# A change to a kernel

A Trainium2 kernel in Tile. Each change is traced through the code before it is run; then its result is given, and at the end why.

## The inputs

From the reference program:

~~~python
kernel_name = 'mk_recurrent_d1_jaxref_r4_cca3bb'
_drawn_inputs = setup_inputs
def setup_inputs(seed: int=0):
    np.random.seed(seed)
    _w = jnp.asarray
    def _L0_attn_setup():
        import jax, jax.numpy as jnp
        import numpy as np
        BATCH, SEQ, D_MODEL, N_HEADS, D_HEAD = (2, 512, 512, 16, 128)
        ATTN_SCALE = np.sqrt(D_HEAD).astype(np.float32)
        IGNORE = jnp.float32(-100000.0)
        key = jax.random.key(seed)
        ks = jax.random.split(key, 5)
        init = 1.0 / np.sqrt(D_MODEL)
        return {'x': jax.random.normal(ks[0], (BATCH, SEQ, D_MODEL), jnp.float32), 'W_Q': jax.random.normal(ks[1], (N_HEADS, D_MODEL, D_HEAD), jnp.float32) * init, 'W_K': jax.random.normal(ks[2], (N_HEADS, D_MODEL, D_HEAD), jnp.float32) * init, 'W_V': jax.random.normal(ks[3], (N_HEADS, D_MODEL, D_HEAD), jnp.float32) * init, 'W_O': jax.random.normal(ks[4], (N_HEADS, D_HEAD, D_MODEL), jnp.float32) * init, 'b_Q': jnp.zeros((N_HEADS, D_HEAD), jnp.float32), 'b_K': jnp.zeros((N_HEADS, D_HEAD), jnp.float32), 'b_V': jnp.zeros((N_HEADS, D_HEAD), jnp.float32), 'b_O': jnp.zeros((D_MODEL,), jnp.float32)}
    _L0_attn_in = _L0_attn_setup()
    def _L0_ffn_setup():
        import jax, jax.numpy as jnp
        import numpy as np
        HIDDEN = 512
        INTER = 1408
        B, S = (2, 512)
        def _ternary(key, shape):
            return jax.random.randint(key, shape, -1, 2).astype(jnp.float32)
        key = jax.random.key(seed)
        ks = jax.random.split(key, 7)
        x = jax.random.normal(ks[0], (B, S, HIDDEN), dtype=jnp.float32)
        gate_w = _ternary(ks[1], (INTER, HIDDEN))
        up_w = _ternary(ks[2], (INTER, HIDDEN))
        down_w = _ternary(ks[3], (HIDDEN, INTER))
        gate_s = jax.random.uniform(ks[4], (INTER,), minval=0.01, maxval=0.1, dtype=jnp.float32)
        up_s = jax.random.uniform(ks[5], (INTER,), minval=0.01, maxval=0.1, dtype=jnp.float32)
        down_s = jax.random.uniform(ks[6], (HIDDEN,), minval=0.01, maxval=0.1, dtype=jnp.float32)
        return {'x': x, 'gate_w': gate_w, 'up_w': up_w, 'down_w': down_w, 'gate_s': gate_s, 'up_s': up_s, 'down_s': down_s}
    _L0_ffn_in = _L0_ffn_setup()
    _d = {'L0_attn_x': _L0_attn_in['x'], 'L0_attn_W_Q': _L0_attn_in['W_Q'], 'L0_attn_W_K': _L0_attn_in['W_K'], 'L0_attn_W_V': _L0_attn_in['W_V'], 'L0_attn_W_O': _L0_attn_in['W_O'], 'L0_attn_b_Q': _L0_attn_in['b_Q'], 'L0_attn_b_K': _L0_attn_in['b_K'], 'L0_attn_b_V': _L0_attn_in['b_V'], 'L0_attn_b_O': _L0_attn_in['b_O'], 'L0_ffn_gate_w': _L0_ffn_in['gate_w'], 'L0_ffn_up_w': _L0_ffn_in['up_w'], 'L0_ffn_down_w': _L0_ffn_in['down_w'], 'L0_ffn_gate_s': _L0_ffn_in['gate_s'], 'L0_ffn_up_s': _L0_ffn_in['up_s'], 'L0_ffn_down_s': _L0_ffn_in['down_s']}
    _x0 = _d['L0_attn_x']
    _d['L0_attn_x'] = jax.random.normal(jax.random.fold_in(jax.random.key(seed), 1), (4, 512, 512), dtype=_x0.dtype)
    del _x0
    return _d
def setup_inputs(seed=0):
    import zlib
    import numpy as np
    out = dict(_drawn_inputs(seed))
    spreads = {'L0_attn_b_Q': (0.0, 0.315),
     'L0_attn_b_K': (0.0, 0.8),
     'L0_attn_b_V': (0.0, 0.1),
     'L0_attn_b_O': (0.0, 0.1)}
    factors = {}
    for name, (base, spread) in spreads.items():
        noise = np.random.default_rng([zlib.crc32(name.encode()), seed]).standard_normal(out[name].shape)
        drawn = base * np.exp(spread * noise) if base else spread * noise
        out[name] = jnp.asarray(drawn.astype(out[name].dtype))
    for name, factor in factors.items():
        out[name] = (out[name] * factor).astype(out[name].dtype)
    return out
~~~

## The kernel

This version passes the check below.

~~~python
import math
from contextlib import ExitStack
import concourse.bass as bass
import concourse.tile as tile
from concourse import mybir
from concourse.bass import ts
from concourse.masks import make_causal_mask, make_identity
from concourse._compat import with_exitstack
F32 = mybir.dt.float32
F32R = mybir.dt.float32r
I32 = mybir.dt.int32
AF = mybir.ActivationFunctionType
ALU = mybir.AluOpType
AX = mybir.AxisListType
PSUM = bass.MemoryType.PSUM
P = 128
HG = 2
IGNORE = -100000.0
EPS = 1e-5
BIG = 3.0e38
WARM = 24
LOW_BITS = (1 << 12) - 1
class Split:
    def __init__(self, hi, lo):
        self.hi, self.lo = hi, lo
    def __getitem__(self, at):
        return Split(self.hi[at], self.lo[at])
    @property
    def hi32(self):
        return self.hi.bitcast(F32)
@with_exitstack
def kernel_body(
    ctx: ExitStack,
    tc: tile.TileContext,
    x: bass.AP,
    w_q: bass.AP,
    w_k: bass.AP,
    w_v: bass.AP,
    w_o: bass.AP,
    consts: bass.AP,
    b_o: bass.AP,
    gate_w: bass.AP,
    up_w: bass.AP,
    down_w: bass.AP,
    down_s: bass.AP,
    out: bass.AP,
):
    nc = tc.nc
    B, S, D = x.shape
    H, E = w_o.shape[0], w_o.shape[1]
    NF = gate_w.shape[0]
    ND = D // P
    NT = S // P
    NG = H // HG
    SCALE = 1.0 / math.sqrt(E)
    const = ctx.enter_context(tc.tile_pool(name="const", bufs=1))
    keep = ctx.enter_context(tc.tile_pool(name="keep", bufs=1))
    dram = ctx.enter_context(tc.tile_pool(name="dram", bufs=1, space=bass.MemoryType.DRAM))
    xnT = [
        Split(
            keep.tile([P, ND, S], F32R, name=f"xh{b}", tag=f"xh{b}"),
            keep.tile([P, ND, S], F32R, name=f"xl{b}", tag=f"xl{b}"),
        )
        for b in range(B)
    ]
    acc_d = [
        [dram.tile([P, D], F32, name=f"acc{b}_{t}", tag=f"acc{b}_{t}") for t in range(NT)]
        for b in range(B)
    ]
    def mm3(ps, a, b, first, last):
        nc.tensor.matmul(ps, a.hi, b.lo, start=first, stop=False)
        nc.tensor.matmul(ps, a.hi, b.hi, start=False, stop=False)
        nc.tensor.matmul(ps, a.lo, b.hi, start=False, stop=last)
    with ExitStack() as at:
        lnp = at.enter_context(tc.tile_pool(name="lnp", bufs=NT))
        small = at.enter_context(tc.tile_pool(name="small", bufs=8))
        rawp = at.enter_context(tc.tile_pool(name="rawp", bufs=4))
        wqkp = at.enter_context(tc.tile_pool(name="wqkp", bufs=2))
        wvop = at.enter_context(tc.tile_pool(name="wvop", bufs=1))
        qkp = at.enter_context(tc.tile_pool(name="qkp", bufs=1))
        vp = at.enter_context(tc.tile_pool(name="vp", bufs=2 * NT))
        pp = at.enter_context(tc.tile_pool(name="pp", bufs=1))
        zp = at.enter_context(tc.tile_pool(name="zp", bufs=HG + 1))
        ap = at.enter_context(tc.tile_pool(name="ap", bufs=4))
        ps_st = at.enter_context(tc.tile_pool(name="ps_st", bufs=3, space=PSUM))
        ps_mm = at.enter_context(tc.tile_pool(name="ps_mm", bufs=5, space=PSUM))
        x_in = {}
        def load_x(b, t):
            xt = lnp.tile([P, D], F32, name="xt", tag="xt")
            nc.sync.dma_start(out=xt, in_=x[b, ts(t, P), :])
            x_in[b, t] = xt
        ident = const.tile([P, P], F32, name="ident")
        mask = const.tile([P, S], F32, name="mask")
        eps = const.tile([P, 1], F32, name="eps")
        def load_const(src, shape, name):
            t = const.tile(shape, F32, name=name)
            nc.gpsimd.dma_start(out=t, in_=src)
            return t
        load_on = [nc.sync]
        def stage(src, name):
            r = rawp.tile([P, D], F32, name=name, tag="raw")
            load_on[0].dma_start(out=r, in_=src)
            return r
        def split_w(dst, raw):
            nc.scalar.copy(dst.hi, raw)
            nc.gpsimd.tensor_tensor(dst.lo, raw, dst.hi32, ALU.subtract)
        def flat(s):
            return Split(s.hi.rearrange("p c e -> p (c e)"), s.lo.rearrange("p c e -> p (c e)"))
        def weight(pool, shape, name, tag):
            return Split(
                pool.tile(shape, F32R, name=name + "h", tag=tag + "h"),
                pool.tile(shape, F32R, name=name + "l", tag=tag + "l"),
            )
        wq, wk, wv, wo = {}, {}, {}, {}
        pending = []
        def split_pending(n):
            for due, dst, raw in [p for p in pending if p[0] <= n]:
                split_w(dst, raw)
            pending[:] = [p for p in pending if p[0] > n]
        def prepare(due, dst, src, name):
            pending.append((due, dst, stage(src, name)))
        def prepare_qk(h, due, due_k=None):
            for d, src, n, when in ((wq, w_q, "wq", due), (wk, w_k, "wk", due_k or due)):
                d[h] = weight(wqkp, [P, ND, E], f"{n}{h}", n)
                prepare(when, flat(d[h]), src[h].rearrange("p c e -> p (c e)"), f"{n}r{h}")
        def prepare_v(g, due):
            wv[g] = weight(wvop, [P, ND, HG * E], f"wv{g}", "wv")
            half = ND // 2
            for i in range(2):
                c = slice(i * half, (i + 1) * half)
                src = w_v[g][:, c, :].rearrange("p c e -> p (c e)")
                prepare(due, flat(wv[g][:, c, :]), src, f"wvr{g}_{i}")
        def prepare_o(g, due):
            wo[g] = weight(wvop, [P, HG, D], f"wo{g}", "wo")
            for i in range(HG):
                prepare(due, wo[g][:, i, :], w_o[g * HG + i], f"wor{g}_{i}")
        xn_of, lo_of = {}, {}
        mv_of, ln_of = {}, {}
        def ln_stats(b, tt):
            mv = small.tile([P, len(tt), 2], F32, name="mv")
            for k, t in enumerate(tt):
                st = small.tile([P, 6], F32, name="st")
                nc.vector.bn_stats(out=st, in_=x_in[b, t])
                nc.vector.bn_aggr(out=mv[:, k, :], in_=st)
            mv_of[b, tuple(tt)] = mv
        def ln_sd(b, tt):
            mv = mv_of.pop((b, tuple(tt)))
            sd = small.tile([P, len(tt)], F32, name="sd")
            nc.scalar.activation(sd, mv[:, :, 1], AF.Sqrt, bias=eps)
            for k, t in enumerate(tt):
                ln_of[b, t] = mv[:, k, :], sd[:, k : k + 1]
        def table(func):
            nc.scalar.activation(small.tile([P, 1], F32, name="junk"), eps, func)
        def warm_up():
            junk = ps_st.tile([P, NT, P], F32, name="warm", tag="st")
            for k in range(WARM):
                nc.tensor.transpose(junk[:, k % NT, :], ident, ident)
        def ln_normalize(b, t):
            xt = x_in.pop((b, t))
            mv, sd = ln_of.pop((b, t))
            rstd = small.tile([P, 1], F32, name="rstd")
            nc.vector.reciprocal(rstd, sd)
            xn = lnp.tile([P, D], F32, name="xn")
            nc.vector.tensor_scalar(xn, xt, mv[:, 0:1], rstd, ALU.subtract, ALU.mult)
            xn_of[b, t] = xn
        def ln_transpose(b, t):
            xn = xn_of.pop((b, t))
            pool, tag = ((ps_st, "st"), (ps_mm, "mm"))[t % 2]
            tr = pool.tile([P, ND, P], F32, name="tr", tag=tag)
            for c in range(ND):
                nc.tensor.transpose(tr[:, c, :], xn[:, ts(c, P)], ident)
            to = xnT[b][:, :, ts(t, P)]
            nc.scalar.copy(to.hi, tr)
            lo_of[b, t] = lambda: nc.vector.tensor_tensor(to.lo, tr, to.hi32, ALU.subtract)
        def ln_low(b, t):
            lo_of.pop((b, t))()
        v_of = {}
        def project_v(g, b, t):
            ps = ps_mm.tile([P, HG * E], F32, name="psv", tag="mm")
            for c in range(ND):
                mm3(ps, xnT[b][:, c, ts(t, P)], wv[g][:, c, :], c == 0, c == ND - 1)
            v = weight(vp, [P, HG * E], f"v{g}_{b}_{t}", "v")
            nc.scalar.copy(v.hi, ps)
            nc.vector.tensor_tensor(v.lo, ps, v.hi32, ALU.subtract)
            v_of.setdefault((g, b), []).append(v)
        def project(b, h, w, bias, name, parts=1):
            ps = ps_mm.tile([P, S], F32, name="ps" + name, tag="mm")
            both = qkp.tile([P, 2, S], F32R, name=name, tag=name)
            q = Split(both[:, 0, :], both[:, 1, :])
            q.both = both
            for k in range(parts):
                at_ = ts(k, S // parts)
                for c in range(ND):
                    mm3(ps[:, at_], w[:, c, :], xnT[b][:, c, at_], c == 0, c == ND - 1)
                yield
                nc.scalar.activation(
                    q.hi[:, at_], ps[:, at_], AF.Identity, bias=bias[:, h : h + 1]
                )
                nc.vector.scalar_tensor_tensor(
                    q.lo[:, at_], ps[:, at_], bias[:, h : h + 1], q.hi32[:, at_],
                    ALU.add, ALU.subtract,
                )
            yield q
        PACK = ((3,), (2,), (1, 0))
        Q = 32
        NQ = P // Q
        NS = NT * (NT + 1) // 2
        row = [t * (t + 1) // 2 * P for t in range(NT)]
        slot = [j * NT - j * (j - 1) // 2 for j in range(NT)]
        def softmax(qT, kT):
            p = pp.tile([P, NS * P], F32, name="p", tag="p")
            of = [p[:, row[t] : row[t] + (t + 1) * P] for t in range(NT)]
            nmax = {}
            for pack in PACK:
                sc = ps_st.tile([P, S], F32, name="sc", tag="st")
                at_ = 0
                where = {}
                for t in pack:
                    n = (t + 1) * P
                    where[t] = sc[:, at_ : at_ + n]
                    if t > 0:
                        mm3(where[t], qT[:, ts(t, P)], kT[:, :n], True, True)
                    at_ += n
                if 0 in pack:
                    two = sc[:, at_ - P : at_ + P]
                    nc.tensor.matmul(two, qT.hi[:, :P], kT.both[:, :, :P], start=True, stop=False)
                    nc.tensor.matmul(where[0], qT.lo[:, :P], kT.hi[:, :P], start=False, stop=True)
                for t in pack:
                    n = (t + 1) * P
                    add = mask[:, S - n :]
                    if t == 0:
                        add = small.tile([P, P], F32, name="add", bufs=1)
                        nc.vector.tensor_tensor(add, two[:, P:], mask[:, S - P :], ALU.add)
                    nmax[t] = small.tile([P, 1], F32, name="nmax", bufs=8)
                    nc.vector.tensor_tensor_reduce(
                        out=of[t],
                        in0=where[t],
                        in1=add,
                        scale=-SCALE,
                        scalar=BIG,
                        op0=ALU.add,
                        op1=ALU.min,
                        accum_out=nmax[t],
                    )
            for pack in PACK:
                for t in pack:
                    tot = small.tile([P, 1], F32, name="tot", bufs=8)
                    rtot = small.tile([P, 1], F32, name="rtot", bufs=8)
                    nc.scalar.activation(
                        of[t], of[t], AF.Exp, bias=nmax[t], scale=-1.0, accum_out=tot
                    )
                    nc.vector.reciprocal(rtot, tot)
                    nc.gpsimd.tensor_scalar(of[t], of[t], rtot, 1.0, ALU.mult, ALU.mult)
            return of
        def turn_p(of):
            sq = pp.tile([P, NQ, NS, Q], F32, name="sq", tag="sq")
            for pack in PACK:
                for t in pack:
                    for j in range(0, t + 1, 2):
                        n = min(2, t + 1 - j)
                        s0 = slot[j] + t - j
                        step = slot[j + 1] + t - j - 1 - s0 if n > 1 else 1
                        src = of[t][:, j * P : (j + n) * P]
                        dst = sq[:, :, s0 : s0 + (n - 1) * step + 1 : step, :]
                        nc.vector.transpose(
                            dst.rearrange("p a s i -> p s a i"),
                            src.rearrange("p (s a i) -> p s a i", s=n, i=Q),
                        )
            by_query = dram.tile([NQ, Q, NQ, NS * Q], F32, name="turn", tag="turn", bufs=2)
            nc.sync.dma_start(
                out=by_query.rearrange("b j a s -> (b j) (a s)"),
                in_=sq.rearrange("p a s i -> p (a s i)"),
            )
            raw = pp.tile([P, NQ, NS * Q], F32, name="ptr", tag="ptr", bufs=2)
            for a in range(NQ):
                nc.sync.dma_start(
                    out=raw[ts(a, Q)], in_=by_query[:, :, a, :].rearrange("b j s -> j b s")
                )
            return raw
        def split_p(raw):
            pt = weight(pp, [P, NS, P], "pt", "pt")
            half = NQ // 2
            for k in range(0, NQ, half):
                src = raw[:, k : k + half].rearrange("p b (s i) -> p b s i", i=Q)
                def dst(part):
                    return part[:, :, k * Q : (k + half) * Q].rearrange(
                        "p s (b i) -> p b s i", i=Q
                    )
                nc.scalar.copy(dst(pt.hi), src)
                nc.vector.tensor_tensor(dst(pt.lo), src, dst(pt.hi32), ALU.subtract)
            return pt
        def transpose_p(of):
            pt = weight(pp, [P, NS, P], "pt", "pt")
            pairs = [(j, t) for j in range(NT) for t in range(j, NT)]
            for s0 in range(0, NS, NT):
                n = min(NT, NS - s0)
                tr = ps_st.tile([P, n, P], F32, name="trp", tag="st")
                for k in range(n):
                    j, t = pairs[s0 + k]
                    nc.tensor.transpose(tr[:, k, :], of[t][:, ts(j, P)], ident)
                to = pt[:, s0 : s0 + n, :]
                nc.scalar.copy(to.hi, tr)
                nc.vector.tensor_tensor(to.lo, tr, to.hi32, ALU.subtract)
            return pt
        def attend(h, pt, vs):
            z = ps_mm.tile([P, NT, P], F32, name="z", tag="mm")
            for j in range(NT):
                c = slice(slot[j], slot[j] + NT - j)
                mm3(z[:, j:, :], vs[j][:, ts(h % HG, E)], pt[:, c, :], j == 0, j == NT - 1)
            zT = weight(zp, [P, NT, P], f"z{h}", "z")
            bias = bv_sb[:, h : h + 1]
            nc.scalar.activation(zT.hi, z, AF.Identity, bias=bias)
            nc.vector.scalar_tensor_tensor(zT.lo, z, bias, zT.hi32, ALU.add, ALU.subtract)
            return zT
        acc_in = {}
        def load_acc(g, b, t, a=None):
            if g > 0:
                if a is None:
                    a = ap.tile([P, D], F32, name="a", tag="a")
                nc.scalar.dma_start(out=a, in_=acc_d[b][t])
                acc_in[b, t] = a
        def project_out(g, b, t, zTs):
            ps = ps_mm.tile([P, D], F32, name="pso", tag="mm")
            for i in range(HG):
                mm3(ps, zTs[i][:, t, :], wo[g][:, i, :], i == 0, i == HG - 1)
            if g == 0:
                a = ap.tile([P, D], F32, name="a", tag="a")
                nc.vector.tensor_tensor(a, ps, bo_bc, ALU.add)
            else:
                a = acc_in.pop((b, t))
                nc.vector.tensor_tensor(a, ps, a, ALU.add)
            nc.sync.dma_start(out=acc_d[b][t], in_=a)
        def small_const():
            t = const.tile([P, 3 * H + 2 * NF], F32, name="consts")
            nc.scalar.dma_start(out=t, in_=consts)
            parts, at_ = [], 0
            for n in (H, H, H, NF, NF):
                parts.append(t[:, at_ : at_ + n])
                at_ += n
            return parts
        n_ffn = 3 * NF
        bits = const.tile([P, D], I32, name="bits")
        looks, looking = list(range(n_ffn)), []
        def load_look():
            if looks:
                k = looks.pop(0)
                src = (gate_w, up_w, down_w)[k % 3][k // 3]
                if k % 3 < 2:
                    src = src.rearrange("p c i -> p (c i)")
                raw = lnp.tile([P, D], F32, name=f"look{k}", tag="xt")
                nc.scalar.dma_start(out=raw, in_=src)
                looking.append(raw)
        def look():
            if looking:
                raw = looking.pop(0)
                nc.vector.tensor_tensor(bits, bits, raw.bitcast(I32), ALU.bitwise_or)
        def low_bits():
            nc.vector.tensor_single_scalar(bits, bits, LOW_BITS, ALU.bitwise_and)
            low = const.tile([P, 1], F32, name="low")
            nc.vector.tensor_reduce(low, bits, AX.X, ALU.max)
            return low
        def any_of(low):
            tot = ps_mm.tile([1, 1], F32, name="lows", tag="mm")
            nc.tensor.matmul(tot, low, ones, start=True, stop=True)
            got = const.tile([1, 1], I32, name="inexact")
            nc.vector.tensor_copy(got, tot)
            return got
        with tc.manual_schedule():
            nc.gpsimd.memset(eps, EPS)
            for t in range(NT):
                load_x(0, t)
            prepare_qk(0, -4, -3)
            prepare_v(0, -2)
            bq_sb, bk_sb, bv_sb, gs_sb, us_sb = small_const()
            table(AF.Sqrt)
            make_identity(nc, ident)
            warm_up()
            nc.gpsimd.memset(bits, 0)
            ones = const.tile([P, 1], F32, name="ones")
            nc.gpsimd.memset(ones, 1.0)
            nc.gpsimd.memset(mask, 0.0)
            make_causal_mask(nc, mask[:, S - P :], mask_val=IGNORE / SCALE)
            ln_stats(0, [0])
            ln_sd(0, [0])
            ln_stats(0, [1])
            ln_sd(0, [1])
            ln_normalize(0, 0)
            split_pending(-4)
            ln_transpose(0, 0)
            ln_stats(0, [2])
            ln_sd(0, [2])
            ln_normalize(0, 1)
            ln_low(0, 0)
            split_pending(-3)
            ln_transpose(0, 1)
            ln_low(0, 1)
            q_of = project(0, 0, wq[0], bq_sb, "q", 2)
            k_of = project(0, 0, wk[0], bk_sb, "k", 2)
            next(q_of)
            split_pending(-2)
            prepare_qk(1, -1)
            ln_stats(0, [3])
            ln_sd(0, [3])
            ln_normalize(0, 2)
            ln_transpose(0, 2)
            ln_normalize(0, 3)
            ln_low(0, 2)
            ln_transpose(0, 3)
            next(k_of)
            ln_low(0, 3)
            next(q_of)
            next(k_of)
            split_pending(-1)
            table(AF.Exp)
            qT = next(q_of)
            kT = next(k_of)
            for t in range(NT):
                load_x(1, t)
            bo_bc = load_const(b_o.broadcast_to([P, D]), [P, D], "bo_bc")
            ds_bc = load_const(down_s.broadcast_to([P, D]), [P, D], "ds_bc")
            project_v(0, 0, 0)
            load_on[0] = nc.scalar
            heads = [(g, b, i) for g in range(NG) for b in range(B) for i in range(HG)]
            zs = {}
            inexact, before, raw = None, None, None
            def attend_last(before, pt):
                g, b, i = before
                zs.setdefault((g, b), []).append(attend(g * HG + i, pt, v_of[g, b]))
            for n, (g, b, i) in enumerate(heads):
                h = g * HG + i
                nxt = heads[n + 1] if n + 1 < len(heads) else None
                gb = g * B + b
                prev = divmod(gb - 1, B) if gb > 0 else None
                ln_next = g == 0 and i == 0 and b + 1 < B
                ln_b = None
                if g == 0 and (b, i) == (0, 0):
                    ln_b = 1
                if g == 0 and i == HG - 1 and b + 2 < B:
                    ln_b = b + 2
                def fill(ks):
                    for t in ks:
                        if i == 0 and not (n == 0 and t == 0):
                            project_v(g, b, t)
                        if i == HG - 1 and prev is not None:
                            project_out(*prev, t, zs[prev])
                if n == 1:
                    pt = split_p(raw)
                of = softmax(qT, kT)
                split_pending(n)
                look()
                half = NT // 2 if nxt is not None else NT - 1
                fill(range(0, half))
                if prev is not None:
                    cut = NT // 2 if n + HG < len(heads) else NT - 1
                    for t in range(cut) if i == 0 else range(cut, NT):
                        load_acc(*prev, t)
                if nxt is None:
                    for k, tag in enumerate(("wvh", "wvl")):
                        two = wvop.tile([P, 2, D], F32, name=f"a_last{k}", tag=tag)
                        for t in range(2):
                            load_acc(g, b, 2 * k + t, two[:, t, :])
                per_g = B * HG
                if (b, i) == (0, HG - 1):
                    prepare_o(g, n + 1)
                if g + 1 < NG:
                    if (b, i) == (1, HG - 1):
                        prepare_qk((g + 1) * HG, (g + 1) * per_g - 2)
                    if (b, i) == (2, HG - 1):
                        prepare_v(g + 1, (g + 1) * per_g - 1)
                    if (b, i) == (B - 1, 0):
                        prepare_qk((g + 1) * HG + 1, (g + 1) * per_g - 1)
                if g > 0:
                    load_look()
                if nxt is not None:
                    raw_next = turn_p(of)
                if n > 1:
                    pt = split_p(raw)
                if nxt is not None:
                    if ln_b is not None and n != 1:
                        ln_stats(ln_b, range(NT))
                    nh = nxt[0] * HG + nxt[2]
                    *_, qT = project(nxt[1], nh, wq[nh], bq_sb, "q")
                    if n == 0:
                        ln_sd(ln_b, range(NT))
                        table(AF.Exp)
                    if ln_next:
                        for t in range(NT):
                            ln_normalize(b + 1, t)
                if nxt is not None:
                    *_, kT = project(nxt[1], nh, wk[nh], bk_sb, "k")
                    raw = raw_next
                if before is not None:
                    attend_last(before, pt)
                if n == 1:
                    ln_stats(ln_b, range(NT))
                if ln_b is not None and n > 0:
                    ln_sd(ln_b, range(NT))
                    table(AF.Exp)
                if ln_next:
                    fill(range(half, NT))
                    for t in range(NT):
                        ln_transpose(b + 1, t)
                        ln_low(b + 1, t)
                    if b + 2 < B:
                        for t in range(NT):
                            load_x(b + 2, t)
                if nxt is None:
                    pt = transpose_p(of)
                if not ln_next:
                    fill(range(half, NT))
                before = g, b, i
                if n == len(heads) - 4:
                    assert not looks and not looking
                    low = low_bits()
                if n == len(heads) - 3:
                    inexact = any_of(low)
            last = (NG - 1, B - 1)
            zs[last].append(attend(H - 1, pt, v_of[last]))
            for t in range(NT):
                project_out(*last, t, zs[last])
    def ffn(exact):
        with ExitStack() as ff:
            fraw = None if exact else ff.enter_context(tc.tile_pool(name="fraw", bufs=2))
            fw = ff.enter_context(tc.tile_pool(name="fw", bufs=6 if exact else 2))
            wdp = ff.enter_context(tc.tile_pool(name="wdp", bufs=1))
            hp = ff.enter_context(tc.tile_pool(name="hp", bufs=NF + 1))
            fp = ff.enter_context(tc.tile_pool(name="fp", bufs=2))
            fa = ff.enter_context(tc.tile_pool(name="fa", bufs=NT if exact else 2))
            ps_g = ff.enter_context(tc.tile_pool(name="ps_g", bufs=2, space=PSUM))
            ps_d = ff.enter_context(tc.tile_pool(name="ps_d", bufs=2, space=PSUM))
            def fsplit(pool, shape, name, tag):
                return Split(
                    pool.tile(shape, F32R, name=name + "h", tag=tag + "h"),
                    pool.tile(shape, F32R, name=name + "l", tag=tag + "l"),
                )
            def fweight(pool, src, name, tag):
                hi = pool.tile([P, D], F32R, name=name + "h", tag=tag + "h")
                if exact:
                    nc.gpsimd.dma_start(out=hi, in_=src)
                    return Split(hi, None)
                lo = pool.tile([P, D], F32R, name=name + "l", tag=tag + "l")
                raw = fraw.tile([P, D], F32, name="r" + name, tag="fraw")
                nc.sync.dma_start(out=raw, in_=src)
                nc.scalar.copy(hi, raw)
                nc.vector.tensor_tensor(lo, raw, hi.bitcast(F32), ALU.subtract)
                return Split(hi, lo)
            def mm(ps, acts, w, weights_stay, first, last):
                pairs = [(acts.lo, w.hi), (acts.hi, w.hi)]
                if not exact:
                    pairs.append((acts.hi, w.lo))
                for k, (a, b) in enumerate(pairs):
                    l, r = (b, a) if weights_stay else (a, b)
                    nc.tensor.matmul(
                        ps, l, r, start=first and k == 0, stop=last and k == len(pairs) - 1
                    )
            wd, hid = {}, {}
            def gate_up(b, f):
                ps = {}
                ws = {}
                for n, src in (("g", gate_w), ("u", up_w)):
                    ws[n] = fweight(fw, src[f].rearrange("p c i -> p (c i)"), f"w{n}{f}", "w" + n)
                if b == 0 and f >= NF // 2:
                    for k in range(2 * (f - NF // 2), min(NF, 2 * (f - NF // 2 + 1))):
                        wd[k] = fweight(wdp, down_w[k], f"wd{k}", f"wd{k}")
                for n in "gu":
                    ps[n] = ps_g.tile([P, S], F32, name="p" + n, tag="p" + n)
                    w = Split(ws[n].hi.rearrange("p (c i) -> p c i", i=P),
                              None if exact else ws[n].lo.rearrange("p (c i) -> p c i", i=P))
                    for c in range(ND):
                        mm(ps[n], xnT[b][:, c, :],
                           Split(w.hi[:, c, :], None if exact else w.lo[:, c, :]),
                           True, c == 0, c == ND - 1)
                sg = fp.tile([P, S], F32, name="sg")
                nc.scalar.activation(sg, ps["g"], AF.Silu, scale=gs_sb[:, f : f + 1])
                hd = fp.tile([P, S], F32, name="hd")
                nc.vector.scalar_tensor_tensor(
                    hd, ps["u"], us_sb[:, f : f + 1], sg, ALU.mult, ALU.mult
                )
                s = fsplit(hp, [P, S], f"h{f}", "h")
                nc.scalar.copy(s.hi, hd)
                nc.vector.tensor_tensor(s.lo, hd, s.hi32, ALU.subtract)
                hid.setdefault(b, []).append(s)
            tail_in = {}
            def load_tail(b, tt):
                for t in tt:
                    a = fa.tile([P, D], F32, name="fa")
                    nc.sync.dma_start(out=a, in_=acc_d[b][t])
                    xt = fa.tile([P, D], F32, name="fx")
                    nc.sync.dma_start(out=xt, in_=x[b, ts(t, P), :])
                    tail_in[b, t] = a, xt
            def down(b, t, parts=1):
                if not exact:
                    load_tail(b, [t])
                a, xt = tail_in.pop((b, t))
                o = fp.tile([P, D], F32, name="o")
                for k in range(parts):
                    c = ts(k, D // parts)
                    pd = ps_d.tile([P, D // parts], F32, name="pd")
                    for f in range(NF):
                        w = Split(wd[f].hi[:, c], None if exact else wd[f].lo[:, c])
                        mm(pd, hid[b][f][:, ts(t, P)], w, False, f == 0, f == NF - 1)
                    nc.vector.tensor_tensor(o[:, c], pd, ds_bc[:, c], ALU.mult)
                    nc.scalar.activation(o[:, c], o[:, c], AF.Silu)
                    nc.vector.tensor_tensor(o[:, c], o[:, c], a[:, c], ALU.mult)
                    nc.vector.tensor_tensor(o[:, c], o[:, c], xt[:, c], ALU.add)
                    nc.sync.dma_start(out=out[b, ts(t, P), c], in_=o[:, c])
            with tc.manual_schedule():
                for b in range(B):
                    for f in range(NF):
                        gate_up(b, f)
                        if f == 0 and b > 0:
                            for t in range(NT):
                                down(b - 1, t)
                    if exact:
                        load_tail(b, range(NT))
                for t in range(NT):
                    down(B - 1, t, 2 if t == NT - 1 else 1)
    flag = nc.values_load(inexact, min_val=0, max_val=P * LOW_BITS)
    with tc.If(flag == 0) as cond:
        ffn(True)
    with cond.Else():
        ffn(False)
def kernel(**inputs):
    import numpy as np
    import concourse.bacc as bacc
    from concourse.bass_utils import run_bass_kernel_spmd
    a = {k: np.asarray(v) for k, v in inputs.items()}
    x = a["L0_attn_x"]
    H, D, E = a["L0_attn_W_Q"].shape
    F = a["L0_ffn_gate_w"].shape[0]
    ND, NF = D // P, F // P
    def by_head(w):
        return w.reshape(H, ND, P, E).transpose(0, 2, 1, 3)
    def by_chunk(w):
        return w.reshape(NF, P, ND, P).transpose(0, 3, 2, 1)
    laid = {
        "x": x,
        "w_q": by_head(a["L0_attn_W_Q"]),
        "w_k": by_head(a["L0_attn_W_K"]),
        "w_v": a["L0_attn_W_V"]
        .reshape(H // HG, HG, ND, P, E)
        .transpose(0, 3, 2, 1, 4)
        .reshape(H // HG, P, ND, HG * E),
        "w_o": a["L0_attn_W_O"],
        "consts": np.concatenate(
            [
                a["L0_attn_b_Q"].T,
                a["L0_attn_b_K"].T,
                a["L0_attn_b_V"].T,
                a["L0_ffn_gate_s"].reshape(NF, P).T,
                a["L0_ffn_up_s"].reshape(NF, P).T,
            ],
            axis=1,
        ),
        "b_o": a["L0_attn_b_O"].reshape(1, D),
        "gate_w": by_chunk(a["L0_ffn_gate_w"]),
        "up_w": by_chunk(a["L0_ffn_up_w"]),
        "down_w": a["L0_ffn_down_w"].T.reshape(NF, P, D),
        "down_s": a["L0_ffn_down_s"].reshape(1, D),
    }
    nc = bacc.Bacc("TRN2", target_bir_lowering=False, num_devices=1)
    arrays, args = {}, []
    for name, v in laid.items():
        v = np.ascontiguousarray(v)
        arrays[f"in_{name}"] = v
        args.append(
            nc.dram_tensor(f"in_{name}", v.shape, mybir.dt.from_np(v.dtype), kind="ExternalInput").ap()
        )
    args.append(nc.dram_tensor("out_0", x.shape, F32, kind="ExternalOutput").ap())
    with tile.TileContext(nc) as tc:
        kernel_body(tc, *args)
    r = run_bass_kernel_spmd(nc, [arrays], core_ids=[0])
    return r.results[0]["out_0"]
~~~

## The check

Each version is built for the chip and then run in the instruction-level simulator with its race detector on. The run must end, and the outputs must be finite and agree with the reference within bounds. A version can fail by a data race, a semaphore race, a deadlock, NaN or inf, wrong values, a read of memory that it has not written, or a refusal by the build. The simulator fills memory that was never written with NaN and refuses most reads of bytes that still belong to an earlier tile. Tile gives a tile its slot at its first write; tiles of one tag take their slots in the order in which the code first writes them, while other ready work may be reordered; a deadlock over slots is found when the kernel is built.

## Change 1, to the kernel above

~~~diff
--- before.py
+++ after.py
@@ -443,10 +443,12 @@
                             project_v(g, b, t)
                         if i == HG - 1 and prev is not None:
                             project_out(*prev, t, zs[prev])
+                early = n < HG * HG or nxt is None
                 if n == 1:
                     pt = split_p(raw)
                 of = softmax(qT, kT)
-                split_pending(n)
+                if n > 1 and early:
+                    pt = split_p(raw)
                 look()
                 half = NT // 2 if nxt is not None else NT - 1
                 fill(range(0, half))
@@ -473,8 +475,9 @@
                     load_look()
                 if nxt is not None:
                     raw_next = turn_p(of)
-                if n > 1:
+                if not early:
                     pt = split_p(raw)
+                split_pending(n)
                 if nxt is not None:
                     if ln_b is not None and n != 1:
                         ln_stats(ln_b, range(NT))
~~~

### Trace

1. The diff, in order.
   - Hunk 1a adds the Python flag `early = n < HG * HG or nxt is None`, true for n = 0..3 and the last head.
   - Hunk 1b removes `split_pending(n)` after `softmax` and adds `split_p(raw)` there for early n > 1. It touches tags `raw`, `ptr`, `pth`, `ptl`.
   - Hunk 2 makes the later `split_p(raw)` run only when not early, and puts `split_pending(n)` after it. That is below the `prepare_*` calls and `turn_p`, and above `project`. It touches `raw` (rawp, bufs=4) and the weight tags of wqkp (2) and wvop (1).

2. Is `pt` made exactly once per head from n = 1? At n = 1 the old line before `softmax` makes it; at n = 2, 3 and 63 the new line does; at n = 4..62 the later one does. `raw` was set at the end of the projections of n-1, so it exists. Tag `pt` has one slot, and its previous reader is `attend_last` of n-1, issued earlier. Moving it ahead of `turn_p` only lowers the number of live `ptr` tiles. At n = 63 `transpose_p` still follows `attend_last`. This part holds.

3. Are the split weights written before their first read? B = 4 and HG = 2, so a group has 8 heads.
   - `prepare_o(g, n+1)` at 8g+1 is split at 8g+2. The first `project_out` of group g is at 8g+3.
   - `prepare_qk((g+1)*HG, ...)` at 8g+3 is due at 8g+6. Its first `project` is at 8g+7.
   - `prepare_v` at 8g+5 is due at 8g+7 and read at 8g+8.
   - The second `prepare_qk` at 8g+6 is due at 8g+7 and read by the projection in 8g+8.
   
   Each split still comes before its reader in the code.

4. Do the destination slots come free? The last projection with wq[2g] is in 8g+5, and wq[2g+2] is written in 8g+6. wq[2g+1] is last read in 8g+6, and wq[2g+3] is written in 8g+7. wv[g] is last read by the second `fill` of 8g+6, and wv[g+1] is written in 8g+7. wo[g-1] is last read in 8g+1, and wo[g] is written in 8g+2. None of these destinations blocks.

5. Do the staging tiles still fit? `stage` writes a raw tile by DMA at the prepare call, so its slot is taken there. The slot is held until `split_w` has read the tile with `nc.scalar.copy` and the gpsimd subtract. Tag `raw` has 4 slots. For g = 0:
   - Prologue: qk 2 + v 2 = 4 tiles; splits at -4, -3 and -2 free all four before `prepare_qk(1, -1)`, which is split at -1. Live 0.
   - n = 1: `prepare_o` stages 2. n = 2: split. Live 0.
   - n = 3: `prepare_qk(2, 6)` stages 2. Live 2.
   - n = 5: (b, i) = (2, 1), `prepare_v(1, 7)` stages 2. Live 4.
   - n = 6: (b, i) = (3, 0), `prepare_qk(3, 7)` stages 2 more.
   
   Before the change, `split_pending(6)` ran ahead of these stages and brought the live count to 2, then 4. After the change it runs below them, so the code asks for tiles 5 and 6 while all four slots hold unsplit data.

6. Can something else free a slot? The two oldest tiles, due 6, have their only readers in `split_pending(6)`, now later in iteration 6. The other two are due at 7. No instruction issued before tile 5's DMA reads any of the four.

7. Can those readers overtake the blocked load? `load_on[0] = nc.scalar` is in force, so the load of `wqr3` is issued from ScalarE's queue, and the freeing `nc.scalar.copy(dst.hi, raw)` comes after it on that queue. The Trainium skill's DMA page says that any semaphore wait of a DMA happens on the issuing sequencer before dispatch. Under written order the load holds back the later copy on the same engine. The body is under `tc.manual_schedule()`, whose name and the exact slot counts of the prologue point to issue in written order. The lines of that scheduler are not printed. Under written order the load waits for a release by the copy and the copy waits behind the load.

8. Is any other tag overcommitted by the move? `ptr` stays at 2 tiles between `turn_p` and the later `split_p`. `p` and `sq` keep their order. `xt` and `a` are untouched.

9. Weighing: data flow and destination slots hold, and no unordered access appeared. The one fault is the staging pool at n = 6, six tiles demanded of four slots with the release behind the request on ScalarE's queue. It recurs at every 8g+6 with g+1 < NG, and the first already stops the kernel. The forecast is a slot deadlock, found at build. The residual doubt is a scheduler that would let the copies go ahead of the blocked load.

Verdict before the run: it deadlocks (chance of passing: 7 in 100).

### Result

The version deadlocked.

~~~text
DeadlockException: Deadlock detected!
Tile wqr3_1604 (needed by I-1605, InstDMACopy from kernel.py::102) is waiting for a slot of tag 'raw' of pool 'rawp' (bufs=4); all of that tag's slots are held by wkr2_1035, wqr2_1031, wvr1_0_1430, wvr1_1_1432.
If the tiles on a line above must be live at the same time, raise bufs= for their tag or give some of them another tag.
  line 673, in kernel: with tile.TileContext(nc) as tc:
~~~

## Trying a fix

Steps 5 to 7 found it. `wqr3` is tile 5 at n = 6; the holders `wqr2` and `wkr2` are due 6, `wvr1_0` and `wvr1_1` due 7. The `(B - 1, 0)` call must stage below `split_pending(n)`; `bufs=4` and the late split stay.

~~~diff
--- before.py
+++ after.py
@@ -470,6 +470,4 @@
                     if (b, i) == (2, HG - 1):
                         prepare_v(g + 1, (g + 1) * per_g - 1)
-                    if (b, i) == (B - 1, 0):
-                        prepare_qk((g + 1) * HG + 1, (g + 1) * per_g - 1)
                 if g > 0:
                     load_look()
@@ -479,4 +477,6 @@
                     pt = split_p(raw)
                 split_pending(n)
+                if g + 1 < NG and (b, i) == (B - 1, 0):
+                    prepare_qk((g + 1) * HG + 1, (g + 1) * per_g - 1)
                 if nxt is not None:
                     if ln_b is not None and n != 1:
~~~

At 8g+6 the split now releases two `raw` tiles before two are staged, so the live count goes 4, 2, 4, and 8g+7 splits all four. The weights staged there are first projected in 8g+8, so their split is still in time. No space is added. A second fault hidden behind the build failure remains possible, but the traced `pt`, `ptr` and weight slots leave little room for one. Chance of passing: 93 in 100.

The patched version passed the check.

The run confirms that the build no longer deadlocks and the outputs pass, in the check only, as the patched version was not run on a chip. The patch cures the fault and keeps the late split and the early `split_p(raw)`. It gives up the earlier place of one pair of weight loads. In the cause, "must stage below" is too strong: a larger `bufs` for `raw` is another place to mend, untried, if the space allows.

## Why change 1 failed

The deciding rule comes from the message: a tile needs a free slot of its tag, and here all of them are held. The code adds that the reads that would release the holders are written after the request. In the passing kernel `split_pending(n)` stood straight after `softmax`, above every `prepare_*` call of the iteration, so each head released its due tiles before it staged new ones.

On a chip. The build stops while the instructions are being ordered, so no program exists and nothing reaches a chip.

The trace in hindsight. Step 5 decided it, by counting the live `raw` tiles through n = 6. Step 7 rested partly on scheduler lines that are not printed; the message settles that the releasing copies did not come ahead of the blocked load. The recurrence at later 8g+6 heads, named in step 9, was not reached in the failing build. The trace named no second fault, and the patched version passes with the early `split_p(raw)` that step 2 cleared.

To carry over. When the last use of a tile is moved below the first write of new tiles of the same tag, count the live tiles at each such first write through the tightest iteration and compare with `bufs`. Writing the split weights before their first read does not show that the staging slots suffice.
